# A change to a kernel

A Trainium2 kernel in raw Bass for eight cores. Each change is traced through the code before it is run; then its result is given, and at the end why.

## The inputs

From the reference program:

~~~python
kernel_name = 'mk_macaron_d1_jaxref_1024_391525'
def setup_inputs(seed: int = 0):
    np.random.seed(seed)
    _w = jnp.asarray
    def _L0_attn_setup():
        import jax, jax.numpy as jnp
        import numpy as np
        H = 16
        WIN = 256
        key = jax.random.key(seed)
        k1, k2, k3, k4 = jax.random.split(key, 4)
        B, N, C = (2, 4096, 1024)
        x = jax.random.normal(k1, (B, N, C), dtype=jnp.float32)
        w_qkv = jax.random.normal(k2, (C, 3 * C), dtype=jnp.float32) * 0.02
        w_proj = jax.random.normal(k3, (C, C), dtype=jnp.float32) * 0.02
        b_proj = jax.random.normal(k4, (C,), dtype=jnp.float32) * 0.02
        return {'x': x, 'w_qkv': w_qkv, 'w_proj': w_proj, 'b_proj': b_proj}
    _L0_attn_in = _L0_attn_setup()
    def _L0_ffn_setup():
        import jax, jax.numpy as jnp
        import numpy as np
        B, S, H, E = (4, 2048, 1024, 8)
        key = jax.random.key(seed)
        k1, k2, k3 = jax.random.split(key, 3)
        scale_w = 1.0 / np.sqrt(H)
        return {'x': jax.random.normal(k1, (B, S, H), dtype=jnp.float32), 'router_w': jax.random.normal(k2, (H, E), dtype=jnp.float32) * scale_w, 'router_b': jnp.zeros((E,), dtype=jnp.float32), 'expert_w': jax.random.normal(k3, (E, H, H), dtype=jnp.float32) * scale_w, 'expert_b': jnp.zeros((E, H), dtype=jnp.float32)}
    _L0_ffn_in = _L0_ffn_setup()
    _d = {
        "L0_attn_x": _L0_attn_in["x"],
        "L0_attn_w_qkv": _L0_attn_in["w_qkv"],
        "L0_attn_w_proj": _L0_attn_in["w_proj"],
        "L0_attn_b_proj": _L0_attn_in["b_proj"],
        "L0_ffn_router_w": _L0_ffn_in["router_w"],
        "L0_ffn_router_b": _L0_ffn_in["router_b"],
        "L0_ffn_expert_w": _L0_ffn_in["expert_w"],
        "L0_ffn_expert_b": _L0_ffn_in["expert_b"],
    }
    _x0 = _d["L0_attn_x"]
    _d["L0_attn_x"] = jax.random.normal(jax.random.fold_in(jax.random.key(seed), 1), (32, 2048, 1024), dtype=_x0.dtype)
    del _x0
    return _d
~~~

## The kernel

This version passes the check below. Parts that the changes do not touch are left out, as marked.

~~~python
import numpy as np
import concourse.bass as bass
import concourse.mybir as mybir
from concourse.bass_utils import run_bass_kernel_spmd
F32 = mybir.dt.float32
BF16 = mybir.dt.bfloat16
U32 = mybir.dt.uint32
I32 = mybir.dt.int32
AF = mybir.ActivationFunctionType
ALU = mybir.AluOpType
AX = mybir.AxisListType
B_TOT, S, DM = 32, 2048, 1024
H, DH = 16, 64
NCORE = 8
NSEQ = B_TOT // NCORE
NB = S // 128
NBLK = NSEQ * NB
KC = DM // 128
NE = 8
EPS = 1e-5
NT = NSEQ * S
BAT = 4
NBAT = NBLK // BAT
NPAGE = NBLK + NE - 1
FAR = 1.0e9
LAG = 3
TURN = 2
R_XA = 5
R_XNA = 12
U0, U1 = -20, 4 * NBLK + 27
def chunks_of(b):
    return [c for c in range(3) if 0 <= b % NB + c - 1 < NB]
# ... lines 33 to 41 left out
        for kind, at in (("t2", -18), ("t3", 11)):
# ... lines 43 to 53 left out
        for half, at in ((0, LAG + 4), (1, LAG + 5)):
# ... lines 55 to 57 left out
def by_dve(kind, which):
    return kind in ("proj", "lg", "rk", "t", "t2", "t3")
UNITS = fill_units()
PARTS = {p: i for i, p in enumerate(
    [(26, "P"), (27, "P"), (28, "P"), (28, "X"), (28, "Y"), (30, "P"), (31, "P"), (32, "P"), (32, "X"), (32, "Y"),
     (33, "P"), (33, "X"), (33, "Y"), (34, "P"), (35, "P"), (36, "P"), (36, "X")])}
UNIT_AT = {(kind, which): i for i, (_, _, kind, which) in enumerate(UNITS)}
BY_ACT = [0]
BY_DVE = [0]
# ... lines 67 to 69 left out
STEP_UNITS = {(u, at): [] for u in range(U0, U1) for at in range(2)}
for _i, _x in enumerate(UNITS):
    STEP_UNITS[_x[0], _x[1]].append(_i)
NUNIT = 3
def unit_bank(i):
    return 5 + i % NUNIT
class Queue:
    def __init__(self, eng):
        self.e = eng
        self.seen = {}
    def wait_ge(self, sem, n):
        if n > self.seen.get(sem.name, 0):
            self.e.wait_ge(sem, n)
            self.seen[sem.name] = n
    def landed(self, sems, i):
        if i >= 0:
            self.wait_ge(sems[i % len(sems)], 16 * (i // len(sems) + 1))
    def landed_upto(self, sems, n):
        for j in range(len(sems)):
            done = len(range(j, n, len(sems)))
            self.wait_ge(sems[j], 16 * done)
class K:
    pass
def unit_done(q, k, kind, which):
    q.wait_ge(k.s_u, UNIT_AT[kind, which] + 1)
def unit_out(q, k, i):
    _, _, kind, which = UNITS[i]
    if by_dve(kind, which):
        q.wait_ge(k.s_ud, BY_DVE[i] + 1)
    else:
        q.wait_ge(k.s_ua, BY_ACT[i] + 1)
def const_layout():
    at, out = 0, {}
    for name, n in (("desc", BAT * NE), ("tri", 72), ("p128", 1), ("evec", NE), ("eps", 1), ("none", NPAGE), ("tok", 2 * NBLK),
                    ("ln2", 1), ("zero", 1)):
        out[name] = (at, at + n)
        at += n
    return out, at
CONST, NCONST = const_layout()
def build_nc():
    nc = bass.Bass("TRN2", target_bir_lowering=False)
    k = K()
    k.x_d = nc.dram_tensor("x", [NT, DM], F32, kind="ExternalInput").ap()
    k.y_d = nc.dram_tensor("y", [NT + 512, DM], F32, kind="ExternalOutput").ap()
    k.wqkv_d = nc.dram_tensor("wqkv", [128, KC, 3 * DM], F32, kind="ExternalInput").ap()
    k.wproj_d = nc.dram_tensor("wproj", [128, KC, DM], F32, kind="ExternalInput").ap()
    k.bproj_d = nc.dram_tensor("bproj", [1, DM], F32, kind="ExternalInput").ap()
    k.rw_d = nc.dram_tensor("rw", [128, KC, NE], F32, kind="ExternalInput").ap()
    k.rb_d = nc.dram_tensor("rb", [1, NE], F32, kind="ExternalInput").ap()
    k.ew_d = nc.dram_tensor("ew", [16, 128, NE, 512], F32, kind="ExternalInput").ap()
    k.eb_d = nc.dram_tensor("eb", [2, NE * 512], F32, kind="ExternalInput").ap()
    k.cf_d = nc.dram_tensor("cf", [128, NCONST], F32, kind="ExternalInput").ap()
    k.cb_d = nc.dram_tensor("cb", [128, 640], BF16, kind="ExternalInput").ap()
    k.xs_d = nc.dram_tensor("xs", [NPAGE * 128, DM], BF16, kind="ExternalOutput").ap()
    k.ys_d = nc.dram_tensor("ys", [NPAGE * 128, DM], BF16, kind="ExternalOutput").ap()
    k.x2_d = nc.dram_tensor("x2", [NT + 512, DM], BF16, kind="ExternalOutput").ap()
    k.meta_d = nc.dram_tensor("meta", [NPAGE * 128, 2], F32, kind="ExternalOutput").ap()
    k.wkc_d = nc.dram_tensor("wkc", [16, 128, NE * 512], BF16, kind="ExternalOutput").ap()
    k.ebc_d = nc.dram_tensor("ebc", [2, 128, NE * 512], BF16, kind="ExternalOutput").ap()
    k.tab_d = nc.dram_tensor("tab", [2, 128], U32, kind="ExternalOutput").ap()
    held = []
    def sb(name, shape, dtype):
        t = nc.sbuf_tensor(name, shape, dtype)
        held.append(t)
        return t.__enter__()
    def drop(n):
        while len(held) > n:
            held.pop().__exit__(None, None, None)
    def sem(name):
        s = nc.semaphore(name)
        held.append(s)
        return s.__enter__()
    def sems(name, n):
        return [sem(f"{name}{i}") for i in range(n)]
    k.cf = sb("cf_sb", [128, NCONST], F32)
    k.cb = sb("cb_sb", [128, 640], BF16)
    k.rw = sb("rw_sb", [128, KC, NE], BF16)
    k.rb = sb("rb_sb", [128, NE], F32)
# ... lines 148 to 174 left out
    k.lim = sb("lim", [128, NE], F32)
    k.cur = sb("cur", [128, NE], F32)
    k.lc = sb("lc", [128, NE], F32)
    k.nxt = sb("nxt", [128, 1], F32)
    k.te = sb("te", [128, NE], F32)
    k.tf = sb("tf", [128, 1], F32)
    k.nmin = sb("nmin", [128, 4, 4], F32)
    k.sums = sb("sums", [128, 4, 4], F32)
    k.rec = sb("rec", [128, 4, 4], F32)
    k.meta = sb("meta_sb", [128, NBLK, 2], F32)
    k.mz = sb("meta_zero", [128, 2 * NPAGE], F32)
    shared = len(held)
    k.wk = [sb(f"wk{i}", [128, NE * 512], BF16) for i in range(16)]
    k.eb = [sb(f"eb{i}_sb", [128, NE * 512], BF16) for i in range(2)]
    experts = len(held)
    k.xa = sb("xa", [128, R_XA, DM], F32)
    k.xna = sb("xna", [128, R_XNA, DM], BF16)
    k.xnaT = sb("xnaT", [128, 2, KC, 128], BF16)
    drop(experts)
    k.xpg = sb("xpg", [128, 3, DM], BF16)
    k.xsT = sb("xsT", [128, 2, KC, 128], BF16)
    both = len(held)
    k.yst = sb("yst", [128, 3, DM], BF16)
    drop(both)
    k.x2g = sb("x2g", [128, 4, DM], BF16)
    k.z = sb("z", [128, 3, DM], F32)
    k.yo = sb("yo", [128, 3, DM], F32)
    k.mt = sb("mt", [128, NPAGE, 2], F32)
    k.me = sb("me", [128, NPAGE], F32)
    k.ix = sb("ix", [128, NPAGE], U32)
    drop(shared)
    k.wqk = sb("wqk", [128, KC, 2 * DM], BF16)
    k.wv = sb("wv", [128, KC, DM], BF16)
    k.xnT = sb("xnT", [128, 2, KC, 256], BF16)
    k.wp = sb("wp", [128, KC, DM], BF16)
    k.kT = sb("kT", [128, KC, 6 * 128], BF16)
    k.qT = sb("qT", [128, KC, 6 * 128], BF16)
    k.v = sb("vtok", [128, 8, DM], BF16)
    k.p = sb("p", [128, 4, 4 * 384], BF16)
    k.pT = sb("pT", [128, 4, 12, 128], BF16)
    k.aT = sb("aT", [128, 2, KC, 128], BF16)
    k.xn2 = sb("xn2", [128, 2, DM], BF16)
    k.x1 = sb("x1", [128, 8, DM], BF16)
    k.ysg = sb("ysg", [128, 2, DM], BF16)
    k.xb = sb("xb", [128, 2, DM], F32)
    k.xn3 = sb("xn3", [128, 8, DM], BF16)
    k.xn3T = sb("xn3T", [128, 2, KC, 128], BF16)
    drop(shared)
    ps = nc.psum_tensor("PS", [128, 4096], F32)
    held.append(ps)
    k.ps = ps.__enter__()
    drop(len(held) - 1)
    pt = nc.psum_tensor("PT", [128, 8192], BF16)
    held.append(pt)
    k.pt = pt.__enter__()
    k.s_c = sems("const", 5)
    k.s_eb = sems("expert_bias", 2)
    k.s_wk = sems("expert_w", 16)
    k.s_wb = sems("attn_w", 4)
    k.s_xa = sems("xa_in", R_XA)
    k.s_tp = sem("xa_turned")
    k.s_xe = sem("xa_T")
    k.s_sc = [sems("scatterA", R_XNA), sems("scatterC", 8)]
    k.s_xpg = sems("page_in", 3)
    k.s_pgT = sem("page_turned")
    k.s_pge = sem("page_evicted")
    k.s_ys = sems("ys_out", 3)
    k.s_tab = sems("tab", 4)
    k.s_g = sems("ysg_in", 2)
    k.s_xb = sems("xb_in", 2)
    k.s_x2o = sems("x2_out", 4)
    k.s_mz = sem("meta_zero")
    k.s_mzo = sem("meta_cleared")
    k.s_ms = sems("meta_out", 8)
    k.s_mt = sems("meta_in", 3)
    k.s_wc = sems("expert_copy", 18)
    k.s_x2g = sems("x2_gathered", 4)
    k.s_ix = sem("page_tokens")
    k.s_z = sem("x2_with_bias")
    k.s_y = sems("y_out", 3)
    k.s_mv = sems("ln_stats", 3)
    k.s_inv = sems("ln_inv", 3)
    k.s_xn = sems("ln_done", 3)
    k.s_lg = sem("logits")
    k.s_ls = sem("logits_shifted")
    k.s_ex = sem("router_exp")
# ... lines 261 to 266 left out
    k.s_bias = sem("bias_added")
    k.s_x1 = sem("x1")
    k.s_xbp = sem("x1_bproj")
    k.s_u = sem("unit")
# ... lines 271 to 276 left out
    k.s_pn = sem("p_normed")
    k.s_pv = sem("pv")
    k.s_at = sem("aT")
    with nc.Block() as block:
        block.tensor(lambda e: tensor_program(Queue(e), k))
# ... lines 282 to 284 left out
        block.sync(lambda e: sync_program(Queue(e), k))
    drop(0)
    return nc
def bank(k, i, off=0, width=512):
    return k.ps[:, 512 * i + off:512 * i + off + width]
def cf(k, name, p=128):
    a, b = CONST[name]
    return k.cf[0:p, a:b]
def logit_cols(m):
    return 512 * (m % 2)
def rank_cols(m):
    return 512 * (2 + m % 2)
GROUPS = [(0, 8), (8, 40), (40, NPAGE)]
class ExpertOffsets:
    def __init__(self, eng):
        self.e = eng
        self.reg = eng.alloc_register("expert")
    def load(self, entry):
        self.e.reg_load(self.reg, entry)
        return self.e.snap(self.reg, min_val=0, max_val=(NE - 1) * 512)
    def give_back(self, v, aps):
        for ap in aps:
            self.e.free_register(bass.RegisterHandle(self.e.lower_ap(ap).regref, self.e.engine))
        self.e.free_register(self.e.lower_val(v * 2))
        self.e.free_register(v.val)
def tensor_program(q, k):
    t = q.e
    def logits(b, src, at):
        for kk in range(KC):
            i = t.matmul(k.ps[:, at:at + NE], src[:, kk, :], k.rw[:, kk, :], start=(kk == 0), stop=(kk == KC - 1))
        return i
    def ranks(m, at):
        q.wait_ge(k.s_oh, m + 1)
        oh = k.oh[:, m % 2, :, :]
        tri, ones = k.cb[:, 0:128], k.cb[:, 128:256]
        for j in range(BAT + 1):
            out = k.ps[:, at + NE * j:at + NE * (j + 1)]
            if j < BAT:
                i = t.matmul(out, tri, oh[:, j, :], start=True, stop=(j == 0))
            for a in range(j):
                i = t.matmul(out, ones, oh[:, a, :], start=(a == 0 and j == BAT), stop=(a == j - 1))
        return i
    def turn_page(n):
        q.landed(k.s_xpg, n)
        q.wait_ge(k.s_pge, n - 1)
        for kk in range(KC):
            at = 1024 * (6 + n % 2) + 128 * kk
            m = t.transpose(k.pt[:, at:at + 128], k.xpg[:, n % 3, 128 * kk:128 * kk + 128], k.cb[:, 256:384])
        m.then_inc(k.s_pgT, 1)
    offsets = ExpertOffsets(t)
    def experts(c):
        q.landed(k.s_tab[2 * c + 1:2 * c + 2], 0)
        v = offsets.load(k.tabrow[0:1, c, 0:1])
        turn_page(c * NPAGE)
        for i in range(NPAGE):
            n = c * NPAGE + i
            if i + 1 < NPAGE:
                turn_page(n + 1)
            if i == 0:
                for j in range(16):
                    q.wait_ge(k.s_wk[j], 16 * (c + 1))
            q.wait_ge(k.s_pge, n + 1)
            q.wait_ge(k.s_bias, 2 * (n - 3) + 2)
            aps = [k.wk[j][:, bass.ds(v, 512)] for j in range(16)]
            ahead = None
            for kk in range(KC):
                for half in range(2):
                    m = t.matmul(bank(k, 2 * (n % 3) + half), k.xsT[:, n % 2, kk, :], aps[2 * kk + half],
                                 start=(kk == 0), stop=(kk == KC - 1))
                if kk == 3 and i + 1 < NPAGE:
                    ahead = offsets.load(k.tabrow[0:1, c, i + 1:i + 2])
            m.then_inc(k.s_xl, 1)
            offsets.give_back(v, aps)
            v = ahead
    def scores(u, pair):
        b, qd = u // 4, u % 4
        f = 2 * qd + pair
        ch = chunks_of(b)
        first = b + ch[0] - 1
        runs = []
        for j in range(len(ch)):
            at = (first + j) % 6
            if runs and runs[-1][0] + runs[-1][1] == at:
# ... lines 368 to 375 left out
        for at, n, j in runs:
            for sub in range(2):
                rows = slice(64 * sub, 64 * sub + 64)
                t.matmul(bank(k, 2 * pair + sub, 128 * j, 128 * n), k.qT[rows, f, 128 * (b % 6):128 * (b % 6) + 128],
                         k.kT[rows, f, 128 * at:128 * (at + n)], start=True, stop=False, skip_group_check=True)
        side = [j for j, c in enumerate(ch) if c != 1]
        w = 256 if len(side) == 2 else 128
        a = 384 if ch[0] == 0 else 512
        for sub in range(2):
            at = 512 * (2 * pair + sub) + 128 * side[0]
            out = bass.AP(k.ps, at, [[4096, 128], [256, w // 128], [1, 128]])
            m = t.matmul(out, k.cb[:, 256:384], k.cb[:, a:a + w], start=False, stop=True, skip_group_check=True)
        m.then_inc(k.s_s, 1)
    def unit(i):
        _, _, kind, which = UNITS[i]
        out = unit_bank(i)
        ident = k.cb[:, 256:384]
        if i >= NUNIT:
            unit_out(q, k, i - NUNIT)
        if kind == "t":
            old, pair = which
            n = 2 * len(chunks_of(old // 4))
            q.wait_ge(k.s_pn, old + 1)
            for j in range(n):
                at = 128 * (pair * n + j)
                m = t.transpose(k.pt[:, 1024 * out + 128 * j:1024 * out + 128 * j + 128], k.p[:, old % 4, at:at + 128], ident)
        elif kind == "t2":
            b = which[0]
            q.wait_ge(k.s_xn[1], b + 1)
            for j in range(KC):
                m = t.transpose(k.pt[:, 1024 * out + 128 * j:1024 * out + 128 * j + 128], k.xn2[:, b % 2, 128 * j:128 * j + 128], ident)
        elif kind == "t3":
            b = which[0]
            q.wait_ge(k.s_xn[2], b + 1)
            for j in range(KC):
                m = t.transpose(k.pt[:, 1024 * out + 128 * j:1024 * out + 128 * j + 128], k.xn3[:, b % 8, 128 * j:128 * j + 128], ident)
# ... lines 412 to 441 left out
    def pv(u):
# ... lines 443 to 447 left out
        for pair in range(2):
            for j, c in enumerate(ch):
                for sub in range(2):
                    h = 4 * qd + 2 * pair + sub
                    at = 512 * 4 + 256 * (u % 2) + 128 * pair
                    m = t.matmul(k.ps[64 * sub:64 * sub + 64, at:at + 128], k.v[:, (b + c - 1) % 8, 64 * h:64 * h + 64],
                                 k.pT[:, u % 4, (2 * pair + sub) * len(ch) + j, :],
                                 start=(j == 0), stop=(j == len(ch) - 1))
        m.then_inc(k.s_pv, 1)
    for i in range(5):
        q.landed(k.s_c[i:i + 1], 0)
    def turn_xa(b):
        q.wait_ge(k.s_xn[0], b + 1)
        q.wait_ge(k.s_xe, b - 1)
        for kk in range(KC):
            at = 1024 * (4 + b % 2) + 128 * kk
            m = t.transpose(k.pt[:, at:at + 128], k.xna[:, b % R_XNA, 128 * kk:128 * kk + 128], k.cb[:, 256:384])
        m.then_inc(k.s_tp, 1)
    for b in range(NBLK + 5):
# ... lines 467 to 472 left out
        if 1 <= b <= NBLK:
            q.wait_ge(k.s_xe, b)
            m, j = (b - 1) // BAT, (b - 1) % BAT
            if j == 0:
                q.wait_ge(k.s_rr, m - 1)
            logits(b - 1, k.xnaT[:, (b - 1) % 2, :, :], logit_cols(m) + NE * j).then_inc(k.s_lg, 1)
    experts(0)
    for u in range(U0, U1):
# ... lines 481 to 493 left out
def vector_program(q, k):
    v = q.e
    turn = [0]
    def stats(which, n, src, u=None):
        j = turn[0] = 1 - turn[0]
        v.bn_stats(k.mv6[:, j, 0:6], src[:, 0:512])
        v.bn_stats(k.mv6[:, j, 6:12], src[:, 512:1024])
        if u is not None:
            route_part(u, "Y")
        v.drain()
        q.wait_ge(k.s_inv[which] if which else k.s_xn[0], n - 1)
        v.bn_aggr(k.mva[:, which, n % 2, :], k.mv6[:, j, :]).then_inc(k.s_mv[which], 1)
    def norm(which, n, out, src):
        q.wait_ge(k.s_inv[which], n + 1)
        v.tensor_scalar(out, src, k.mva[:, which, n % 2, 0:1], k.inv[:, which, n % 2, :],
                        op0=ALU.subtract, op1=ALU.mult).then_inc(k.s_xn[which], 1)
    def route_reset():
        for x in (k.cnt, k.lim, k.cur, k.lc, k.nxt, k.te):
            v.memset(x[:, :], 0.0)
        v.drain()
    def bat(ap, n=BAT):
        p, f = ap.ap[0], ap.ap[-1]
        return bass.AP(ap.tensor, ap.offset, [list(p), [0, n], list(f)])
    def per(ap, n=NE):
        p, f = ap.ap[0], ap.ap[-1]
        return bass.AP(ap.tensor, ap.offset, [list(p), list(f), [0, n]])
    def choose(m, part):
        lg, oh = k.lg[:, m % 2, :, :], k.oh[:, m % 2, :, :]
        desc = cf(k, "desc")
        if part == 0:
            q.wait_ge(k.s_lg, BAT * (m + 1))
            q.wait_ge(k.s_ex, m - 1)
            at = logit_cols(m)
# ... lines 527 to 539 left out
    def place(m, part):
# ... lines 541 to 561 left out
        elif part == 6:
            v.tensor_tensor(k.dif[:, :], k.nb[:, 0:NE], k.lc[:, :], op=ALU.subtract)
            v.tensor_tensor(k.e8[:, 0, :], k.nb[:, 0:NE], k.ni[:, :], op=ALU.add)
            v.tensor_scalar(k.e8[:, 1, :], k.nb[:, 0:NE], cf(k, "p128"), None, op0=ALU.is_le)
            v.tensor_copy(k.nxt[:, :], k.nb[:, NE:NE + 1])
        elif part == 7:
# ... lines 568 to 587 left out
    def take_ranks(at):
        return v.tensor_tensor(k.rk[:, :, :], k.ps[:, at:at + (BAT + 1) * NE], bat(k.cnt[:, :], BAT + 1), op=ALU.add)
    def route1(m):
        for part in range(6):
            choose(m, part)
            if part < 5:
                v.drain()
    def route2(m):
        for part in range(13):
            place(m, part)
            if part < 12:
                v.drain()
    def route_part(u, where):
        for (r, at), part in PARTS.items():
            if at == where and (u - r) % 16 == 0 and 0 <= (u - r) // 16 < NBAT:
                m = NBAT + (u - r) // 16
                if part < 5:
                    choose(m, part + 1)
                else:
                    place(m, part - 4)
                return True
        return False
    def table(c):
        v.tensor_tensor(k.te[:, :], k.te[:, :], cf(k, "evec"), op=ALU.mult)
        v.drain()
        v.tensor_reduce(k.tf[:, :], k.te[:, :], axis=AX.X, op=ALU.add)
        v.drain()
        v.tensor_copy(k.tabcol[:, c:c + 1], k.tf[:, :]).then_inc(k.s_te, 1)
    offsets = ExpertOffsets(v)
    def bias(i):
        n = i
        at = offsets.load(k.tabrow[0:1, 0, i:i + 1])
        aps = [k.eb[half][:, bass.ds(at, 512)] for half in range(2)]
        q.wait_ge(k.s_xl, n + 1)
        q.landed(k.s_ys, n - 3)
        for half in range(2):
            v.tensor_tensor(k.yst[:, n % 3, 512 * half:512 * half + 512], bank(k, 2 * (n % 3) + half), aps[half],
                            op=ALU.add).then_inc(k.s_bias, 1)
        offsets.give_back(at, aps)
    def tokens(g):
        a, b = GROUPS[g]
        q.landed(k.s_mt[g:g + 1], 0)
        v.scalar_tensor_tensor(k.me[:, a:b], k.mt[:, a:b, 0], 0.5, cf(k, "none")[:, a:b], op0=ALU.is_le, op1=ALU.mult)
        v.drain()
        v.scalar_tensor_tensor(k.ix[:, a:b], k.mt[:, a:b, 0], -1.0, k.me[:, a:b], op0=ALU.add,
                               op1=ALU.add).then_inc(k.s_ix, 1)
    def gated_bias(i):
        at = offsets.load(k.tabrow[0:1, 1, i:i + 1])
        aps = [k.eb[half][:, bass.ds(at, 512)] for half in range(2)]
        q.landed(k.s_x2g, i)
        q.wait_ge(k.s_bias, 2 * (NPAGE + i - 3) + 2)
        for half in range(2):
            h = slice(512 * half, 512 * half + 512)
            m = v.scalar_tensor_tensor(k.z[:, i % 3, h], aps[half], k.mt[:, i, 1:2], k.x2g[:, i % 4, h],
                                       op0=ALU.mult, op1=ALU.add)
        m.then_inc(k.s_z, 1)
        offsets.give_back(at, aps)
    def finish(i):
        n = NPAGE + i
        q.wait_ge(k.s_xl, n + 1)
        q.wait_ge(k.s_z, i + 1)
        q.landed(k.s_y, i - 3)
        for half in range(2):
            h = slice(512 * half, 512 * half + 512)
            v.scalar_tensor_tensor(k.yo[:, i % 3, h], bank(k, 2 * (n % 3) + half), k.mt[:, i, 1:2], k.z[:, i % 3, h],
                                   op0=ALU.mult, op1=ALU.add).then_inc(k.s_bias, 1)
    def row_min(u, pair):
        w = 128 * len(chunks_of(u // 4))
        q.wait_ge(k.s_s, 2 * u + pair + 1)
        v.tensor_reduce(k.nmin[:, u % 4, 2 * pair:2 * pair + 2],
                        bass.AP(k.ps, 1024 * pair, [[4096, 128], [512, 2], [1, w]]),
                        axis=AX.X, op=ALU.min).then_inc(k.s_m, 1)
    def recip(u):
        q.wait_ge(k.s_e, 4 * u + 4)
        q.wait_ge(k.s_pn, u - 3)
        v.reciprocal(k.rec[:, u % 4, :], k.sums[:, u % 4, :]).then_inc(k.s_rc, 1)
        if route_part(u + 1, "P"):
            v.drain()
    def first_residual(b, u):
        q.landed(k.s_g, b)
        q.landed(k.s_xb, b)
        q.landed(k.s_x2o, b - 8)
        v.scalar_tensor_tensor(k.x1[:, b % 8, :], k.ysg[:, b % 2, :], k.gate[:, 0, b:b + 1], k.xb[:, b % 2, :],
                               op0=ALU.mult, op1=ALU.add).then_inc(k.s_x1, 1)
        route_part(u, "X")
        v.drain()
        stats(1, b, k.x1[:, b % 8, :], u)
    def evict(i):
        _, _, kind, which = UNITS[i]
        src = bank(k, unit_bank(i))
        q.wait_ge(k.s_u, i + 1)
        if kind == "t":
            old, pair = which
            n = 2 * len(chunks_of(old // 4))
            q.wait_ge(k.s_pv, old - 3)
            at = 1024 * unit_bank(i)
            m = v.tensor_copy(k.pT[:, old % 4, pair * n:pair * n + n, :], k.pt[:, at:at + 128 * n])
        elif kind == "t2":
            b = which[0]
            if b >= 4:
                unit_done(q, k, "qk", (b // 2 - 2, 7))
            at = 1024 * unit_bank(i)
            m = v.tensor_copy(k.xnT[:, b // 2 % 2, :, 128 * (b % 2):128 * (b % 2) + 128], k.pt[:, at:at + 1024])
        elif kind == "t3":
            b = which[0]
            if b >= 2:
# ... lines 694 to 710 left out
    def evict_all(u, at, last):
        for i in STEP_UNITS[u, at]:
            kind, which = UNITS[i][2:]
            if by_dve(kind, which) and (kind == "proj") == last:
                evict(i)
    def alone(u):
        for where in ("X", "Y"):
            route_part(u, where)
            v.drain()
# ... lines 720 to 775 left out
    table(1)
    q.wait_ge(k.s_eb[0], 32)
    q.wait_ge(k.s_eb[1], 32)
    q.landed(k.s_tab[3:4], 0)
    tokens(0)
# ... lines 781 to 788 left out
def scalar_program(q, k):
    a = q.e
    def ln_inv(which, n):
        j = n % 2
        q.wait_ge(k.s_mv[which], n + 1)
        a.activation(k.lnv[:, which, j, :], k.mva[:, which, j, 1:2], AF.Ln, bias=cf(k, "eps"), scale=1.0)
        a.drain()
        q.wait_ge(k.s_xn[which], n - 1)
        a.activation(k.inv[:, which, j, :], k.lnv[:, which, j, :], AF.Exp, bias=cf(k, "zero"),
                     scale=-0.5).then_inc(k.s_inv[which], 1)
    def norm0(b):
        j = b % 2
        a.activation(k.nmi[:, j, 0:1], k.mva[:, 0, j, 0:1], AF.Copy, bias=0.0, scale=-1.0)
        a.drain()
        a.activation(k.nmi[:, j, 1:2], k.nmi[:, j, 0:1], AF.Copy, bias=0.0, scale=k.inv[:, 0, j, :])
        a.drain()
        q.landed(k.s_sc[0], b - R_XNA)
        a.activation(k.xna[:, b % R_XNA, :], k.xa[:, b % R_XA, :], AF.Identity, bias=k.nmi[:, j, 1:2],
                     scale=k.inv[:, 0, j, :]).then_inc(k.s_xn[0], 1)
    def router_exp(m):
        q.wait_ge(k.s_ls, m + 1)
        q.wait_ge(k.s_rt, m - 1)
        a.activation(k.ex[:, m % 2, :, :], k.lg[:, m % 2, :, :], AF.Exp, bias=cf(k, "ln2"), scale=1.0).then_inc(k.s_ex, 1)
    def store_ys(i):
        n = i
        q.wait_ge(k.s_bias, 2 * n + 2)
        a.dma_start(k.ys_d[128 * i:128 * i + 128, :], k.yst[:, n % 3, :]).then_inc(k.s_ys[n % 3], 16)
    def exp(u, h):
        w = 128 * len(chunks_of(u // 4))
        q.wait_ge(k.s_m, 2 * u + h // 2 + 1)
        if u >= 4:
            unit_done(q, k, "t", (u - 4, 1))
        a.activation(k.p[:, u % 4, w * h:w * (h + 1)], bank(k, h, 0, w), AF.Exp, bias=k.nmin[:, u % 4, h:h + 1],
                     scale=-1.0, accum_out=k.sums[:, u % 4, h:h + 1]).then_inc(k.s_e, 1)
    def evict(i):
        _, _, kind, which = UNITS[i]
        src = bank(k, unit_bank(i))
        q.wait_ge(k.s_u, i + 1)
        if kind == "v":
            b, half = which
            q.wait_ge(k.s_pv, 4 * (b - 6))
            m = a.copy(k.v[:, b % 8, 512 * half:512 * half + 512], src)
        else:
            g, j = which
            f = 2 * (j // 2)
            at = 256 * (g % 3)
            if j % 2 == 0:
                m = a.activation(k.qT[:, f:f + 2, at:at + 256], src, AF.Copy, bias=0.0, scale=-0.125)
            else:
                m = a.copy(k.kT[:, f:f + 2, at:at + 256], src)
        m.then_inc(k.s_ua, 1)
    def evict_all(u, at):
        for i in STEP_UNITS[u, at]:
            if not by_dve(*UNITS[i][2:]):
                evict(i)
    def evict_page(n):
        q.wait_ge(k.s_pgT, n + 1)
        q.wait_ge(k.s_xl, n - 1)
        at = 1024 * (6 + n % 2)
        a.copy(k.xsT[:, n % 2, :, :], k.pt[:, at:at + 1024]).then_inc(k.s_pge, 1)
    def evict_pv(u):
        b, half = u // 4, u % 4 // 2
        q.wait_ge(k.s_pv, u + 1)
        if b >= 2:
            q.wait_ge(k.s_u, UNIT_AT[("proj", (b - 2, 1))] + 1)
        a.copy(k.aT[:, b % 2, 4 * half:4 * half + 4, :], bank(k, 4)).then_inc(k.s_at, 1)
    for i in range(5):
        q.landed(k.s_c[i:i + 1], 0)
    def evict_xa(b):
        q.wait_ge(k.s_tp, b + 1)
        q.wait_ge(k.s_lg, b - 1)
        at = 1024 * (4 + b % 2)
        a.copy(k.xnaT[:, b % 2, :, :], k.pt[:, at:at + 1024]).then_inc(k.s_xe, 1)
    for b in range(NBLK + 5):
        if b < NBLK:
# ... lines 864 to 884 left out
        if (u - 9) % 4 == 0 and 0 <= (u - 9) // 4 < NBLK:
            ln_inv(2, (u - 9) // 4)
        evict_all(u, 1)
        if (u - LAG) % 2 == 1 and 0 <= u - LAG < 4 * NBLK:
            evict_pv(u - LAG)
        if (u - 28) % 16 == 0 and 0 <= (u - 28) // 16 < NBAT:
            router_exp(NBAT + (u - 28) // 16)
    for i in range(NPAGE):
        evict_page(NPAGE + i)
def gpsimd_program(q, k):
    p = q.e
    def expert_weights(j):
        p.dma_start(k.wk[j][:, :], k.ew_d[j]).then_inc(k.s_wk[j], 16)
    def expert_biases():
        for j in range(2):
            p.dma_start(k.eb[j][:, :], k.eb_d[j:j + 1, :].partition_broadcast(128)).then_inc(k.s_eb[j], 16)
    def weights_again(js):
        for j in js:
            p.dma_start(k.wk[j][:, :], k.wkc_d[j]).then_inc(k.s_wk[j], 16)
    def scatter(c, b, src):
        p.indirect_dma_start(k.xs_d, bass.IndirectOffsetOnAxis(k.slot[:, c, b:b + 1], 0), src,
                             None).then_inc(k.s_sc[c][b % len(k.s_sc[c])], 16)
    def gather_ys(b):
        p.indirect_dma_start(k.ysg[:, b % 2, :], None, k.ys_d,
                             bass.IndirectOffsetOnAxis(k.slot[:, 0, b:b + 1], 0)).then_inc(k.s_g[b % 2], 16)
    def scatter_meta(b):
        p.indirect_dma_start(k.meta_d, bass.IndirectOffsetOnAxis(k.slot[:, 1, b:b + 1], 0), k.meta[:, b, :],
                             None).then_inc(k.s_ms[b % 8], 16)
    def gather_x2(i):
        q.wait_ge(k.s_ix, 1 + sum(a <= i for a, _ in GROUPS[1:]))
        q.wait_ge(k.s_z, i - 3)
        p.indirect_dma_start(k.x2g[:, i % 4, :], None, k.x2_d,
                             bass.IndirectOffsetOnAxis(k.ix[:, i:i + 1], 0)).then_inc(k.s_x2g[i % 4], 16)
    def scatter_y(i):
        q.wait_ge(k.s_bias, 2 * (NPAGE + i) + 2)
        p.indirect_dma_start(k.y_d, bass.IndirectOffsetOnAxis(k.ix[:, i:i + 1], 0), k.yo[:, i % 3, :],
                             None).then_inc(k.s_y[i % 3], 16)
    def norm_p(u):
        w = 128 * len(chunks_of(u // 4))
        q.wait_ge(k.s_rc, u + 1)
        for h in range(4):
            x = k.p[:, u % 4, w * h:w * (h + 1)]
            m = p.tensor_scalar(x, x, k.rec[:, u % 4, h:h + 1], 1.0, op0=ALU.mult, op1=ALU.mult)
        m.then_inc(k.s_pn, 1)
    def add_bproj(b):
        q.wait_ge(k.s_xn[1], b + 1)
        x = k.x1[:, b % 8, :]
        p.tensor_tensor(x, x, k.bproj[:, :], op=ALU.add).then_inc(k.s_xbp, 1)
    p.dma_start(k.rw[:, :, :], k.rw_d).then_inc(k.s_c[2], 16)
    p.dma_start(k.bproj[:, :], k.bproj_d[0:1, :].partition_broadcast(128)).then_inc(k.s_c[3], 16)
    expert_weights(0)
    for m in range(NBAT):
        if m + 1 < 16:
            expert_weights(m + 1)
        if m == 0:
            expert_biases()
        q.wait_ge(k.s_rt, m + 1)
        for b in range(BAT * m, BAT * (m + 1)):
            scatter(0, b, k.xna[:, b % R_XNA, :])
    q.wait_ge(k.s_xl, NPAGE)
    for j in range(18):
        q.landed(k.s_wc[j:j + 1], 0)
    p.dma_start(k.wqk[:, :, 0:DM], k.wqkv_d[:, :, 0:DM]).then_inc(k.s_wb[0], 16)
    p.dma_start(k.wqk[:, :, DM:2 * DM], k.wqkv_d[:, :, DM:2 * DM]).then_inc(k.s_wb[1], 16)
    q.landed_upto(k.s_ys, NPAGE)
    for u in range(U0 - 8, U1):
        if 0 <= u - 1 < 4 * NBLK:
            norm_p(u - 1)
        if (u + 28) % 4 == 0 and 0 <= (u + 28) // 4 < NBLK:
            b = (u + 28) // 4
            q.wait_ge(k.s_x1, b - 1)
            gather_ys(b)
            if b == 1:
                p.dma_start(k.wv[:, :, :], k.wqkv_d[:, :, 2 * DM:3 * DM]).then_inc(k.s_wb[2], 16)
            if b == 2:
                p.dma_start(k.wp[:, :, :], k.wproj_d).then_inc(k.s_wb[3], 16)
        if (u + 18) % 4 == 0 and 0 <= (u + 18) // 4 < NBLK:
            add_bproj((u + 18) // 4)
        if u == 4 * NBLK - 12:
            unit_done(q, k, "qk", (NBLK // 2 - 1, 7))
            weights_again(range(0, 7))
        if u == 4 * NBLK + 1:
            q.wait_ge(k.s_s, 8 * NBLK)
            weights_again((9, 10, 11))
        if u == 4 * NBLK + 4:
            q.wait_ge(k.s_pv, 4 * NBLK)
            weights_again((12, 13, 14, 15))
            p.dma_start(k.eb[0][:, :], k.ebc_d[0]).then_inc(k.s_eb[0], 16)
        if u == 4 * NBLK + 6:
            unit_done(q, k, "proj", (NBLK - 1, 1))
            weights_again((7, 8))
            p.dma_start(k.eb[1][:, :], k.ebc_d[1]).then_inc(k.s_eb[1], 16)
        for i in range(BAT):
            if (u - 38 - i) % 16 == 0 and 0 <= (u - 38 - i) // 16 < NBAT:
                m = (u - 38 - i) // 16
                b = BAT * m + i
                q.wait_ge(k.s_rt, NBAT + m + 1)
                scatter(1, b, k.xn3[:, b % 8, :])
                q.wait_ge(k.s_mzo, 16)
                q.landed(k.s_ms, b - 8)
                scatter_meta(b)
    q.wait_ge(k.s_u, len(UNITS))
    q.landed_upto(k.s_sc[1], NBLK)
    q.landed_upto(k.s_x2o, NBLK)
    for i in range(NPAGE + 3):
        if i < NPAGE:
# ... lines 991 to 993 left out
def sync_program(q, k):
    y = q.e
    def load_xa(b):
        q.wait_ge(k.s_xn[0], b - R_XA + 1)
        y.dma_start(k.xa[:, b % R_XA, :], k.x_d[128 * b:128 * b + 128, :]).then_inc(k.s_xa[b % R_XA], 16)
    def table(c):
        q.wait_ge(k.s_te, c + 1)
        y.dma_start(k.tab_d[c, :], k.tabcol[:, c:c + 1]).then_inc(k.s_tab[2 * c], 16)
        q.landed(k.s_tab[2 * c:2 * c + 1], 0)
        y.dma_start(k.tabrow[0:1, c, :], k.tab_d[c:c + 1, :]).then_inc(k.s_tab[2 * c + 1], 16)
    def page(c, i):
        n = c * NPAGE + i
        q.wait_ge(k.s_pgT, n - 2)
        y.dma_start(k.xpg[:, n % 3, :], k.xs_d[128 * i:128 * i + 128, :]).then_inc(k.s_xpg[n % 3], 16)
    def load_xb(b):
        q.wait_ge(k.s_x1, b - 1)
        y.dma_start(k.xb[:, b % 2, :], k.x_d[128 * b:128 * b + 128, :]).then_inc(k.s_xb[b % 2], 16)
    def store_x2(b):
        unit_out(q, k, UNIT_AT["proj", (b, 1)])
        y.dma_start(k.x2_d[128 * b:128 * b + 128, :], k.x1[:, b % 8, :]).then_inc(k.s_x2o[b % 4], 16)
    y.dma_start(k.cf[:, :], k.cf_d).then_inc(k.s_c[0], 16)
    y.dma_start(k.cb[:, :], k.cb_d).then_inc(k.s_c[1], 16)
    y.dma_start(k.rb[:, :], k.rb_d[0:1, :].partition_broadcast(128)).then_inc(k.s_c[4], 16)
    q.wait_ge(k.s_mz, 1)
    y.dma_start(k.meta_d.rearrange("(p a) c -> p (a c)", p=128), k.mz[:, :]).then_inc(k.s_mzo, 16)
    for b in range(NBLK):
        load_xa(b)
    table(0)
    q.landed_upto(k.s_sc[0], NBLK)
    for i in range(NPAGE):
        page(0, i)
        if i < 16:
            q.wait_ge(k.s_wk[i], 16)
            y.dma_start(k.wkc_d[i], k.wk[i][:, :]).then_inc(k.s_wc[i], 16)
        elif i < 18:
            q.wait_ge(k.s_eb[i - 16], 16)
            y.dma_start(k.ebc_d[i - 16], k.eb[i - 16][:, :]).then_inc(k.s_wc[i], 16)
    q.wait_ge(k.s_xl, NPAGE)
    q.landed_upto(k.s_ys, NPAGE)
    for j in range(18):
        q.landed(k.s_wc[j:j + 1], 0)
    for u in range(U0 - 8, U1):
        if (u + 28) % 4 == 0 and 0 <= (u + 28) // 4 < NBLK:
            load_xb((u + 28) // 4)
        if (u - 10) % 4 == 0 and 0 <= (u - 10) // 4 < NBLK:
            store_x2((u - 10) // 4)
    table(1)
    q.landed_upto(k.s_sc[1], NBLK)
    q.landed_upto(k.s_x2o, NBLK)
    q.wait_ge(k.s_u, len(UNITS))
    q.landed_upto(k.s_ms, NBLK)
    for g, (a, b) in enumerate(GROUPS):
        y.dma_start(k.mt[:, a:b, :],
                    k.meta_d[128 * a:128 * b, :].rearrange("(n p) c -> p n c", p=128)).then_inc(k.s_mt[g], 16)
    for i in range(NPAGE):
        page(1, i)
    q.landed_upto(k.s_y, NPAGE)
def _pm_kf(w):
    f = w.shape[1]
    return np.ascontiguousarray(w.reshape(KC, 128, f).transpose(1, 0, 2))
def _pm_ew(w):
    return np.ascontiguousarray(
        w.reshape(NE, KC, 128, 2, 512).transpose(1, 3, 2, 0, 4).reshape(16, 128, NE, 512))
def _consts():
# ... lines 1058 to 1060 left out
    def put(name, x):
        a, b = CONST[name]
        cfa[:, a:b] = x
    put("desc", np.tile(np.arange(NE, 0, -1), BAT)[None, :])
    tri = np.ones((NE + 1, NE))
    tri[:NE] = np.arange(NE)[:, None] > np.arange(NE)[None, :]
    put("tri", tri.reshape(1, -1))
    put("p128", 128.0 * r[:, None])
    put("evec", 512.0 * np.arange(NE)[None, :])
    put("eps", EPS)
    put("none", NT + 1 + r[:, None] + 128 * (np.arange(NPAGE)[None, :] % 4))
    tok = np.zeros((128, NBLK, 2))
    tok[:, :, 0] = r[:, None] + 128 * np.arange(NBLK)[None, :] + 1
    put("tok", tok.reshape(128, -1))
    put("ln2", np.log(2.0))
    cba = np.ones((128, 640), np.float32)
    cba[:, 0:128] = r[:, None] < r[None, :]
    cba[:, 256:384] = np.eye(128)
    cba[:, 384:512] = np.where(r[:, None] <= r[None, :], 0.0, FAR)
    cba[:, 512:640] = np.where(r[:, None] >= r[None, :], 0.0, FAR)
    return cfa, cba.astype(ml_dtypes.bfloat16)
def kernel(L0_attn_x, L0_attn_w_qkv, L0_attn_w_proj, L0_attn_b_proj,
           L0_ffn_router_w, L0_ffn_router_b, L0_ffn_expert_w, L0_ffn_expert_b):
    x = np.asarray(L0_attn_x, dtype=np.float32)
    cfa, cba = _consts()
    eb = np.asarray(L0_ffn_expert_b, dtype=np.float32).reshape(NE, 2, 512)
    w = {
        "wqkv": _pm_kf(np.asarray(L0_attn_w_qkv, dtype=np.float32)),
# ... lines 1089 to 1103 left out
~~~

## The check

Each version is built for the chip and then run in the instruction-level simulator with its race detector on. The run must end, and the outputs must be finite and agree with the reference within bounds. A version can fail by a data race, a semaphore race, a deadlock, NaN or inf, wrong values, a read of memory that it has not written, or a refusal by the build. The simulator fills memory that was never written with NaN and refuses most reads of bytes that still belong to an earlier tile.

## Change 1, to the kernel above

~~~diff
--- before.py
+++ after.py
@@ -184,41 +184,52 @@
     k.meta = sb("meta_sb", [128, NBLK, 2], F32)
     k.mz = sb("meta_zero", [128, 2 * NPAGE], F32)
     shared = len(held)
-    k.wk = [sb(f"wk{i}", [128, NE * 512], BF16) for i in range(16)]
-    k.eb = [sb(f"eb{i}_sb", [128, NE * 512], BF16) for i in range(2)]
+    k.wk = [[sb(f"wk{i}", [128, NE * 512], BF16) for i in range(16)], [None] * 16]
+    k.eb = [[sb(f"eb{i}_sb", [128, NE * 512], BF16) for i in range(2)], [None] * 2]
     experts = len(held)
     k.xa = sb("xa", [128, R_XA, DM], F32)
     k.xna = sb("xna", [128, R_XNA, DM], BF16)
     k.xnaT = sb("xnaT", [128, 2, KC, 128], BF16)
     drop(experts)
-    k.xpg = sb("xpg", [128, 3, DM], BF16)
-    k.xsT = sb("xsT", [128, 2, KC, 128], BF16)
-    both = len(held)
+    k.xpg = [sb("xpg", [128, 3, DM], BF16), None]
+    k.xsT = [sb("xsT", [128, 2, KC, 128], BF16), None]
     k.yst = sb("yst", [128, 3, DM], BF16)
-    drop(both)
+    drop(shared)
+    k.ysg = sb("ysg", [128, 2, DM], BF16)
+    k.xb = sb("xb", [128, 2, DM], F32)
+    k.xn2 = sb("xn2", [128, 2, DM], BF16)
+    k.xnT = sb("xnT", [128, 2, KC, 256], BF16)
+    k.wv = sb("wv", [128, KC, DM], BF16)
+    k.v = sb("vtok", [128, 8, DM], BF16)
+    k.x1 = sb("x1", [128, 8, DM], BF16)
+    k.xn3 = sb("xn3", [128, 8, DM], BF16)
+    k.kT = sb("kT", [128, KC, 6 * 128], BF16)
+    k.qT = sb("qT", [128, KC, 6 * 128], BF16)
+    k.p = sb("p", [128, 4, 4 * 384], BF16)
+    k.pT = sb("pT", [128, 4, 12, 128], BF16)
+    k.wp = sb("wp", [128, KC, DM], BF16)
+    k.aT = sb("aT", [128, 2, KC, 128], BF16)
+    k.xn3T = sb("xn3T", [128, 2, KC, 128], BF16)
+    k.wqk = sb("wqk", [128, KC, 2 * DM], BF16)
+    drop(shared)
+    for i in range(9):
+        k.wk[1][i] = sb(f"wl{i}", [128, NE * 512], BF16)
+    k.z = sb("z", [128, 3, DM], F32)
+    sb("unused", [128, 2, DM], BF16)
+    for i in range(9, 12):
+        k.wk[1][i] = sb(f"wl{i}", [128, NE * 512], BF16)
+    for i in range(2):
+        k.eb[1][i] = sb(f"el{i}_sb", [128, NE * 512], BF16)
     k.x2g = sb("x2g", [128, 4, DM], BF16)
-    k.z = sb("z", [128, 3, DM], F32)
     k.yo = sb("yo", [128, 3, DM], F32)
+    k.xsT[1] = sb("xlT", [128, 2, KC, 128], BF16)
+    k.xpg[1] = sb("xlg", [128, 3, DM], BF16)
     k.mt = sb("mt", [128, NPAGE, 2], F32)
     k.me = sb("me", [128, NPAGE], F32)
     k.ix = sb("ix", [128, NPAGE], U32)
-    drop(shared)
-    k.wqk = sb("wqk", [128, KC, 2 * DM], BF16)
-    k.wv = sb("wv", [128, KC, DM], BF16)
-    k.xnT = sb("xnT", [128, 2, KC, 256], BF16)
-    k.wp = sb("wp", [128, KC, DM], BF16)
-    k.kT = sb("kT", [128, KC, 6 * 128], BF16)
-    k.qT = sb("qT", [128, KC, 6 * 128], BF16)
-    k.v = sb("vtok", [128, 8, DM], BF16)
-    k.p = sb("p", [128, 4, 4 * 384], BF16)
-    k.pT = sb("pT", [128, 4, 12, 128], BF16)
-    k.aT = sb("aT", [128, 2, KC, 128], BF16)
-    k.xn2 = sb("xn2", [128, 2, DM], BF16)
-    k.x1 = sb("x1", [128, 8, DM], BF16)
-    k.ysg = sb("ysg", [128, 2, DM], BF16)
-    k.xb = sb("xb", [128, 2, DM], F32)
-    k.xn3 = sb("xn3", [128, 8, DM], BF16)
-    k.xn3T = sb("xn3T", [128, 2, KC, 128], BF16)
+    sb("unused2", [128, 2048 - 16 * NPAGE], mybir.dt.uint8)
+    for i in range(12, 16):
+        k.wk[1][i] = sb(f"wl{i}", [128, NE * 512], BF16)
     drop(shared)
     ps = nc.psum_tensor("PS", [128, 4096], F32)
     held.append(ps)
@@ -242,7 +253,7 @@
     k.s_tab = sems("tab", 4)
     k.s_g = sems("ysg_in", 2)
     k.s_xb = sems("xb_in", 2)
-    k.s_x2o = sems("x2_out", 4)
+    k.s_x2o = sems("x2_out", 8)
     k.s_mz = sem("meta_zero")
     k.s_mzo = sem("meta_cleared")
     k.s_ms = sems("meta_out", 8)
@@ -325,11 +336,12 @@
                 i = t.matmul(out, ones, oh[:, a, :], start=(a == 0 and j == BAT), stop=(a == j - 1))
         return i
     def turn_page(n):
+        c = n // NPAGE
         q.landed(k.s_xpg, n)
         q.wait_ge(k.s_pge, n - 1)
         for kk in range(KC):
             at = 1024 * (6 + n % 2) + 128 * kk
-            m = t.transpose(k.pt[:, at:at + 128], k.xpg[:, n % 3, 128 * kk:128 * kk + 128], k.cb[:, 256:384])
+            m = t.transpose(k.pt[:, at:at + 128], k.xpg[c][:, n % 3, 128 * kk:128 * kk + 128], k.cb[:, 256:384])
         m.then_inc(k.s_pgT, 1)
     offsets = ExpertOffsets(t)
     def experts(c):
@@ -345,11 +357,11 @@
                     q.wait_ge(k.s_wk[j], 16 * (c + 1))
             q.wait_ge(k.s_pge, n + 1)
             q.wait_ge(k.s_bias, 2 * (n - 3) + 2)
-            aps = [k.wk[j][:, bass.ds(v, 512)] for j in range(16)]
+            aps = [k.wk[c][j][:, bass.ds(v, 512)] for j in range(16)]
             ahead = None
             for kk in range(KC):
                 for half in range(2):
-                    m = t.matmul(bank(k, 2 * (n % 3) + half), k.xsT[:, n % 2, kk, :], aps[2 * kk + half],
+                    m = t.matmul(bank(k, 2 * (n % 3) + half), k.xsT[c][:, n % 2, kk, :], aps[2 * kk + half],
                                  start=(kk == 0), stop=(kk == KC - 1))
                 if kk == 3 and i + 1 < NPAGE:
                     ahead = offsets.load(k.tabrow[0:1, c, i + 1:i + 2])
@@ -617,7 +629,7 @@
     def bias(i):
         n = i
         at = offsets.load(k.tabrow[0:1, 0, i:i + 1])
-        aps = [k.eb[half][:, bass.ds(at, 512)] for half in range(2)]
+        aps = [k.eb[0][half][:, bass.ds(at, 512)] for half in range(2)]
         q.wait_ge(k.s_xl, n + 1)
         q.landed(k.s_ys, n - 3)
         for half in range(2):
@@ -633,7 +645,7 @@
                                op1=ALU.add).then_inc(k.s_ix, 1)
     def gated_bias(i):
         at = offsets.load(k.tabrow[0:1, 1, i:i + 1])
-        aps = [k.eb[half][:, bass.ds(at, 512)] for half in range(2)]
+        aps = [k.eb[1][half][:, bass.ds(at, 512)] for half in range(2)]
         q.landed(k.s_x2g, i)
         q.wait_ge(k.s_bias, 2 * (NPAGE + i - 3) + 2)
         for half in range(2):
@@ -845,7 +857,7 @@
         q.wait_ge(k.s_pgT, n + 1)
         q.wait_ge(k.s_xl, n - 1)
         at = 1024 * (6 + n % 2)
-        a.copy(k.xsT[:, n % 2, :, :], k.pt[:, at:at + 1024]).then_inc(k.s_pge, 1)
+        a.copy(k.xsT[n // NPAGE][:, n % 2, :, :], k.pt[:, at:at + 1024]).then_inc(k.s_pge, 1)
     def evict_pv(u):
         b, half = u // 4, u % 4 // 2
         q.wait_ge(k.s_pv, u + 1)
@@ -894,13 +906,13 @@
 def gpsimd_program(q, k):
     p = q.e
     def expert_weights(j):
-        p.dma_start(k.wk[j][:, :], k.ew_d[j]).then_inc(k.s_wk[j], 16)
+        p.dma_start(k.wk[0][j][:, :], k.ew_d[j]).then_inc(k.s_wk[j], 16)
     def expert_biases():
         for j in range(2):
-            p.dma_start(k.eb[j][:, :], k.eb_d[j:j + 1, :].partition_broadcast(128)).then_inc(k.s_eb[j], 16)
+            p.dma_start(k.eb[0][j][:, :], k.eb_d[j:j + 1, :].partition_broadcast(128)).then_inc(k.s_eb[j], 16)
     def weights_again(js):
         for j in js:
-            p.dma_start(k.wk[j][:, :], k.wkc_d[j]).then_inc(k.s_wk[j], 16)
+            p.dma_start(k.wk[1][j][:, :], k.wkc_d[j]).then_inc(k.s_wk[j], 16)
     def scatter(c, b, src):
         p.indirect_dma_start(k.xs_d, bass.IndirectOffsetOnAxis(k.slot[:, c, b:b + 1], 0), src,
                              None).then_inc(k.s_sc[c][b % len(k.s_sc[c])], 16)
@@ -941,11 +953,14 @@
         q.wait_ge(k.s_rt, m + 1)
         for b in range(BAT * m, BAT * (m + 1)):
             scatter(0, b, k.xna[:, b % R_XNA, :])
+    q.landed_upto(k.s_sc[0], NBLK)
+    q.wait_ge(k.s_lg, NBLK)
+    q.wait_ge(k.s_xn[0], NBLK)
+    p.dma_start(k.wqk[:, :, 0:DM], k.wqkv_d[:, :, 0:DM]).then_inc(k.s_wb[0], 16)
+    p.dma_start(k.wqk[:, :, DM:2 * DM], k.wqkv_d[:, :, DM:2 * DM]).then_inc(k.s_wb[1], 16)
     q.wait_ge(k.s_xl, NPAGE)
     for j in range(18):
         q.landed(k.s_wc[j:j + 1], 0)
-    p.dma_start(k.wqk[:, :, 0:DM], k.wqkv_d[:, :, 0:DM]).then_inc(k.s_wb[0], 16)
-    p.dma_start(k.wqk[:, :, DM:2 * DM], k.wqkv_d[:, :, DM:2 * DM]).then_inc(k.s_wb[1], 16)
     q.landed_upto(k.s_ys, NPAGE)
     for u in range(U0 - 8, U1):
         if 0 <= u - 1 < 4 * NBLK:
@@ -962,18 +977,28 @@
             add_bproj((u + 18) // 4)
         if u == 4 * NBLK - 12:
             unit_done(q, k, "qk", (NBLK // 2 - 1, 7))
-            weights_again(range(0, 7))
+            weights_again((0, 1, 2, 3, 4, 12, 13, 14, 15))
+        if u == 4 * NBLK - 8:
+            q.wait_ge(k.s_pv, 4 * NBLK - 12)
+            weights_again((5,))
+        if u == 4 * NBLK - 6:
+            unit_done(q, k, "t3", (NBLK - 5, 0))
+            for b in range(NBLK - 8, NBLK - 4):
+                q.landed(k.s_x2o, b)
+            q.wait_ge(k.s_xn[2], NBLK - 4)
+            weights_again((7,))
         if u == 4 * NBLK + 1:
             q.wait_ge(k.s_s, 8 * NBLK)
             weights_again((9, 10, 11))
         if u == 4 * NBLK + 4:
             q.wait_ge(k.s_pv, 4 * NBLK)
-            weights_again((12, 13, 14, 15))
-            p.dma_start(k.eb[0][:, :], k.ebc_d[0]).then_inc(k.s_eb[0], 16)
-        if u == 4 * NBLK + 6:
-            unit_done(q, k, "proj", (NBLK - 1, 1))
-            weights_again((7, 8))
-            p.dma_start(k.eb[1][:, :], k.ebc_d[1]).then_inc(k.s_eb[1], 16)
+            weights_again((6,))
+            for j in range(2):
+                p.dma_start(k.eb[1][j][:, :], k.ebc_d[j]).then_inc(k.s_eb[j], 16)
+        if u == 4 * NBLK + 9:
+            q.landed_upto(k.s_x2o, NBLK)
+            q.wait_ge(k.s_xn[2], NBLK)
+            weights_again((8,))
         for i in range(BAT):
             if (u - 38 - i) % 16 == 0 and 0 <= (u - 38 - i) // 16 < NBAT:
                 m = (u - 38 - i) // 16
@@ -1004,13 +1029,13 @@
     def page(c, i):
         n = c * NPAGE + i
         q.wait_ge(k.s_pgT, n - 2)
-        y.dma_start(k.xpg[:, n % 3, :], k.xs_d[128 * i:128 * i + 128, :]).then_inc(k.s_xpg[n % 3], 16)
+        y.dma_start(k.xpg[c][:, n % 3, :], k.xs_d[128 * i:128 * i + 128, :]).then_inc(k.s_xpg[n % 3], 16)
     def load_xb(b):
         q.wait_ge(k.s_x1, b - 1)
         y.dma_start(k.xb[:, b % 2, :], k.x_d[128 * b:128 * b + 128, :]).then_inc(k.s_xb[b % 2], 16)
     def store_x2(b):
         unit_out(q, k, UNIT_AT["proj", (b, 1)])
-        y.dma_start(k.x2_d[128 * b:128 * b + 128, :], k.x1[:, b % 8, :]).then_inc(k.s_x2o[b % 4], 16)
+        y.dma_start(k.x2_d[128 * b:128 * b + 128, :], k.x1[:, b % 8, :]).then_inc(k.s_x2o[b % 8], 16)
     y.dma_start(k.cf[:, :], k.cf_d).then_inc(k.s_c[0], 16)
     y.dma_start(k.cb[:, :], k.cb_d).then_inc(k.s_c[1], 16)
     y.dma_start(k.rb[:, :], k.rb_d[0:1, :].partition_broadcast(128)).then_inc(k.s_c[4], 16)
@@ -1024,10 +1049,10 @@
         page(0, i)
         if i < 16:
             q.wait_ge(k.s_wk[i], 16)
-            y.dma_start(k.wkc_d[i], k.wk[i][:, :]).then_inc(k.s_wc[i], 16)
+            y.dma_start(k.wkc_d[i], k.wk[0][i][:, :]).then_inc(k.s_wc[i], 16)
         elif i < 18:
             q.wait_ge(k.s_eb[i - 16], 16)
-            y.dma_start(k.ebc_d[i - 16], k.eb[i - 16][:, :]).then_inc(k.s_wc[i], 16)
+            y.dma_start(k.ebc_d[i - 16], k.eb[0][i - 16][:, :]).then_inc(k.s_wc[i], 16)
     q.wait_ge(k.s_xl, NPAGE)
     q.landed_upto(k.s_ys, NPAGE)
     for j in range(18):
~~~

### Trace

1. Hunks in order.
- Layout: `k.wk`, `k.eb`, `k.xpg` and `k.xsT` become pairs (first pass, last pass). The attention buffers are reordered. The last-pass set gets its own overlay `wl*`, `el*`, `xlT`, `xlg`, plus two pads.
- `s_x2o` goes from 4 to 8 semaphores; `store_x2` uses `b % 8`.
- `turn_page`, `experts`, `bias`, `gated_bias`, `evict_page`, `page`, `expert_weights`, `weights_again` and the copies to `wkc_d`/`ebc_d` take an index.
- The two `wqk` loads move before the `s_xl` wait, behind three new waits.
- Reloads are regrouped at u = 244, 248, 250, 257, 260 and 265.

2. Offsets in KiB from `shared`, with NBLK = 64 and NPAGE = 71.
- First pass: wk 0–128, eb 128–144, xa 144–164, xna 164–188, xnaT 188–192; after the drop xpg 144–150, xsT 150–154, yst 154–160.
- Attention: ysg 0–4, xb 4–12, xn2 12–16, xnT 16–24, wv 24–40, v 40–56, x1 56–72, xn3 72–88, kT 88–100, qT 100–112, p 112–124, pT 124–136, wp 136–152, aT 152–156, xn3T 156–160, wqk 160–192.
- Last pass: wl0–8 0–72, z 72–84, pad 84–88, wl9–11 88–112, el 112–128, x2g 128–136, yo 136–148, xlT 148–152, xlg 152–158, mt/me/ix/pad 158–160, wl12–15 160–192.
- The pad: 568 + 284 + 284 = 1136 = 16·71, and 2048 − 1136 = 912, so before any allocator rounding wl12 starts at 160. Before any allocator rounding, the peak is still shared + 192 KiB, the peak of the old layout. A few bytes of allocator rounding would only shift wl12–15 within wqk and slightly past it, where no other overlay lives.

3. Early `wqk` load. Does anything still use 160–192? Bytes 160–164 are xa, read by the statistics and `norm0`; `q.wait_ge(k.s_xn[0], NBLK)` closes both, since `norm0` follows `ln_inv`, which waits on the statistics. xna is read by scatters (`landed_upto(k.s_sc[0], NBLK)`) and by `turn_xa` transposes, which precede `s_xe` and so `s_lg` 64. xnaT is read by logits, closed by `q.wait_ge(k.s_lg, NBLK)`. The still-running first pass ends at 160 with yst. PE's logits loop precedes `experts(0)`, so these waits can be met.

4. Do the first attention writes hit live first-pass data? ysg and xb lie on wk0 and wk1. Both gpsimd and sync wait `s_xl` ≥ 71, all `s_wc`, and `landed_upto(k.s_ys, NPAGE)` before the u loop. wp covers eb1, xpg and part of xsT; it is loaded at b = 2, after those waits, and finished output stores imply finished bias adds. Buffers written by DVE and ACT (such as x1, xn2, aT, xn3T) follow `s_g`, which descends from the gather issued after the same waits.

5. u = 244: wl0–4 and wl12–15 cover ysg, xb, xn2, xnT, wv, wqk. The wait is `unit_done(q, k, "qk", (NBLK // 2 - 1, 7))`. The old reload under this wait covered old wqk, wv and xnT (0–56), the same three readers; unit order itself is left out. The new victims are ysg, xb and xn2. `first_residual(63)` reads ysg and xb before LN1, `s_xn[1]`, the t2 transpose and its eviction to xnT, which the last qk group consumes. That chain orders them, given xnT's eviction wait in the left-out unit lines.

6. u = 248: wl5 at 40–48 is v slots 0–3. Their last holders are blocks 56–59. Block 59 is read for blocks 58, 59 and 60; block 60 ends at pv(243). `q.wait_ge(k.s_pv, 4 * NBLK - 12)` is 244, exactly pv(243) done. Blocks 60–63 sit in slots 4–7. gpsimd has already issued `norm_p(247)`, so pv(243) does not wait on it: no cycle.

7. u = 250: wl7 at 56–64 is x1 slots 0–3, blocks 56–59. Readers are `store_x2`, LN2 and earlier users. `landed(k.s_x2o, b)` for b = 56..59 waits 16·8 on semaphores 0–3, whose last increments those stores are. With four semaphores, store 60 would share semaphore 0; the change to eight removes that ambiguity. `s_xn[2]` ≥ 60 means norm(2,59) has read x1. `add_bproj(59)` came at u = 218 and precedes projection eviction. Are these waits reachable? `ln_inv(2,59)` is at u = 245, `store_x2(59)` at 246 and t3(59) around 247; scatters 52–55 at 246–249 are already issued. The key `("t3", (59, 0))` depends on left-out lines; `b = which[0]` shows a tuple beginning with b.

8. The `s_x2o` ring: `first_residual` waits `landed(k.s_x2o, b - 8)`, so store b + 8 comes only after store b landed, and no semaphore has two increments in flight. As the Trainium skill's DMA page warns, an intermediate count proves nothing; one semaphore per slot meets that. The visible semaphores total about 130 with some hidden; four more likely still fit.

9. u = 257: wl9–11 are exactly kT and qT; `s_s` ≥ 512 is 2·256 scores. u = 260: wl6 is v slots 4–7, and el covers p and 4 KiB of pT; `s_pv` ≥ 256 implies pT read, hence p transposed. u = 265: wl8 is x1 slots 4–7; `landed_upto(k.s_x2o, NBLK)` and `s_xn[2]` ≥ 64 close stores and LN2. `store_x2(63)` is at sync u = 262, and norm(2,63) needs scatter 55 from u = 249. u = 265 lies below U1 = 283.

10. Are all weights reloaded once? 0–4, 12–15; 5; 7; 9–11; 6; 8: sixteen, each raising `s_wk[j]` to 32, the value `experts(1)` awaits. el0 and el1 raise `s_eb` to 32, awaited before `gated_bias`.

11. Other last-pass overlays.
- xlg over aT and xn3T slot 0, and mt over xn3T slot 1: sync waits `s_u` = len(UNITS), and the reading proj and lg matmuls are units.
- xlT over wp: ACT waits `s_pgT` 72, which PE raises after its units.
- yo over wp: DVE waits `s_xl`.
- z over xn3: DVE waits `s_x2g`; the gathers follow `landed_upto(k.s_sc[1], NBLK)`.
- x2g over pT: gpsimd passed `s_pv` 256.
- me and ix follow `s_mt`.

12. Do names match across passes? `turn_page` and `evict_page` use n // 71: n = 70 gives 0 and n = 71 gives 1. `page(c, i)` and `experts(c)` agree. `bias` uses index 0 and `gated_bias` index 1. Operand shapes and engines are unchanged.

13. No fault found. The riskiest new access is the wl7 reload over x1 slots 0–3 while blocks 60–63 are live; `q.landed(k.s_x2o, b)` with `q.wait_ge(k.s_xn[2], NBLK - 4)` closes it. What remains uncertain is the left-out unit order and key. The forecast is a pass.

Verdict before the run: it passes the check (chance of passing: 86 in 100).

### Result

The version passed the check. It also gave the right result on a Trainium2 chip.

## Why change 1 passed

A near version failed with a semaphore race:

~~~text
SemaphoreRace: Pool (I-45512) waits for semaphore $170 x2_out0 >= 240, which can be met by SP (I-46620) (incremented it to 240) and also by SP (I-46628) (incremented it to 256): on hardware the wait may pass after either.
~~~

From that version to this one:

~~~diff
--- before.py
+++ after.py
@@ -254,5 +254,5 @@
     k.s_g = sems("ysg_in", 2)
     k.s_xb = sems("xb_in", 2)
-    k.s_x2o = sems("x2_out", 4)
+    k.s_x2o = sems("x2_out", 8)
     k.s_mz = sem("meta_zero")
     k.s_mzo = sem("meta_cleared")
@@ -984,5 +984,6 @@
         if u == 4 * NBLK - 6:
             unit_done(q, k, "t3", (NBLK - 5, 0))
-            q.landed_upto(k.s_x2o, NBLK - 4)
+            for b in range(NBLK - 8, NBLK - 4):
+                q.landed(k.s_x2o, b)
             q.wait_ge(k.s_xn[2], NBLK - 4)
             weights_again((7,))
@@ -1035,5 +1036,5 @@
     def store_x2(b):
         unit_out(q, k, UNIT_AT["proj", (b, 1)])
-        y.dma_start(k.x2_d[128 * b:128 * b + 128, :], k.x1[:, b % 8, :]).then_inc(k.s_x2o[b % 4], 16)
+        y.dma_start(k.x2_d[128 * b:128 * b + 128, :], k.x1[:, b % 8, :]).then_inc(k.s_x2o[b % 8], 16)
     y.dma_start(k.cf[:, :], k.cf_d).then_inc(k.s_c[0], 16)
     y.dma_start(k.cb[:, :], k.cb_d).then_inc(k.s_c[1], 16)
~~~

The change reuses attention buffers for the last-pass weights while later blocks still run. The easiest break is `weights_again((7,))` at u = 250. It overwrites x1 slots 0–3 (blocks 56–59) while store 60 may already be in flight. The reload is safe because `q.landed(k.s_x2o, b)` for b = 56..59 waits for 128 on semaphores 0–3 and `q.wait_ge(k.s_xn[2], NBLK - 4)` closes the LN2 reads. With `b % 8`, stores 56–59 are the last increments those four semaphores ever get.

The near version had four semaphores and `landed_upto(k.s_x2o, NBLK - 4)`. For `x2_out0` that asks for 15·16 = 240. Store 56 brings it to 240 and store 60 to 256, the two SP increments in the message. Nothing orders store 60 after Pool's wait or after store 56 has landed: `first_residual(60)` waits only for store 52.

On a chip, by the Trainium skill's DMA page, increments from store 60 could fill the count before store 56 has landed (not run there). The count of eight is the deciding edit: with four, the new loop would still ask 240 of `x2_out0`. With eight semaphores, `landed_upto` to 60 would ask 112 of semaphores 4–7, which stores 60–63 raise to 128; but Pool already follows stores 52–55 through `add_bproj(60)` to `add_bproj(63)`, so those counts are met before the wait (not run).

In the original kernel Pool waited on `s_x2o` only at the end, for all 64 stores.

The trace in hindsight. Step 7 decided it: it named store 60 sharing semaphore 0 under four semaphores, and the count 16·8 that the new loop waits for.

Step 7 credits the count of eight, and rightly: the loop over blocks 56–59 alone would not remove the ambiguity. Steps 3, 5 and 7 rested partly on left-out lines: where `norm0` and `turn_xa` are called, the unit order and the wait on evicting xnT, and the key `("t3", (59, 0))`. The pass settles that key, since a missing key would stop the build. It also settles that the layout fits (step 2) and that the semaphores suffice (step 8), and the detector reported no race on the overlays.

To carry over. When a reload waits for some of a rotating set of DMA stores while later ones may be in flight, check that each waited count is reached only by the intended store, with no later increment on that semaphore that is ordered after neither the wait nor the stores it counts.
